# Node ordering for the two edge groups: inverting the rank permutation on chip with one-hot matmuls instead of a scatter through DRAM

A Trainium2 kernel in Tile, reviewed for correctness before it was run.

## The reference

~~~python
import numpy as np
import jax
import jax.numpy as jnp
def _softmax(x, axis=-1):
    return jax.nn.softmax(x, axis=axis)
def _gelu(x):
    return jax.nn.gelu(x, approximate=True)
def _silu(x):
    return jax.nn.silu(x)
def _sigmoid(x):
    return jax.nn.sigmoid(x)
def _layernorm(x, axis=-1, eps=1e-05):
    m = jnp.mean(x, axis=axis, keepdims=True)
    v = jnp.var(x, axis=axis, keepdims=True)
    return (x - m) / jnp.sqrt(v + eps)
def _scatter_add(tgt, idx, src, axis=0):
    return tgt.at[idx].add(src)
def _segment_sum(src, seg, n):
    return jax.ops.segment_sum(src, seg, n)
kernel_name = 'mk_gnn_preln_d1_gnn_r8_e85c33'
def setup_inputs(seed: int=0):
    np.random.seed(seed)
    _w = jnp.asarray
    def _rec_inputs():
        import jax
        import jax.numpy as jnp
        _gk = jax.random.key(seed)
        x = -6.415e-05 + 1 * jax.random.normal(jax.random.fold_in(_gk, 1), (1250, 1024), jnp.float32)
        src = jax.random.randint(jax.random.fold_in(_gk, 2), (20000,), 0, 1250, jnp.int32)
        dst = jax.random.randint(jax.random.fold_in(_gk, 3), (20000,), 0, 1250, jnp.int32)
        _o = jnp.argsort(dst, stable=True)
        src = src[_o]
        dst = dst[_o]
        edge_type_8 = jax.random.randint(jax.random.fold_in(_gk, 12), (20000,), 0, 8, jnp.int32)
        return (x, src, dst, edge_type_8)
    x, src, dst, edge_type_8 = _rec_inputs()
    def _L0_gnn_setup():
        import jax, jax.numpy as jnp
        import numpy as np
        N, D, R, E = (1250, 1024, 8, 10000)
        def _rgcn(x, edge_index, edge_type, weight, root, bias):
            src, dst = (edge_index[0], edge_index[1])
            msgs = x[src]
            out = x @ root + bias
            n = x.shape[0]
            for r in range(weight.shape[0]):
                mask = (edge_type == r).astype(x.dtype)
                sums = jax.ops.segment_sum(msgs * mask[:, None], dst, num_segments=n)
                cnt = jax.ops.segment_sum(mask, dst, num_segments=n)
                mean = sums / jnp.maximum(cnt, 1.0)[:, None]
                out = out + mean @ weight[r]
            return out
        key = jax.random.key(seed)
        ks = jax.random.split(key, 8)
        s = 1.0 / np.sqrt(D)
        x = jax.random.normal(ks[0], (N, D), dtype=jnp.float32)
        edge_index = jax.random.randint(ks[1], (2, E), 0, N, dtype=jnp.int64)
        edge_type = jax.random.randint(ks[2], (E,), 0, R, dtype=jnp.int64)
        weight = jax.random.normal(ks[3], (R, D, D), dtype=jnp.float32) * s
        root = jax.random.normal(ks[4], (D, D), dtype=jnp.float32) * s
        bias = jnp.zeros((D,), dtype=jnp.float32)
        w_gate = jax.random.normal(ks[5], (2 * D, D), dtype=jnp.float32) * (1.0 / np.sqrt(2 * D))
        b_gate = jnp.zeros((D,), dtype=jnp.float32)
        return {'x': x, 'edge_index': edge_index, 'edge_type': edge_type, 'weight': weight, 'root': root, 'bias': bias, 'w_gate': w_gate, 'b_gate': b_gate}
    _L0_gnn_all = _L0_gnn_setup()
    _L0_gnn_in = {k: v for k, v in _L0_gnn_all.items() if k in ('weight', 'root', 'bias', 'w_gate', 'b_gate')}
    del _L0_gnn_all
    return {'x': x, 'src': src, 'dst': dst, 'edge_type_8': edge_type_8, 'L0_gnn_weight': _L0_gnn_in['weight'], 'L0_gnn_root': _L0_gnn_in['root'], 'L0_gnn_bias': _L0_gnn_in['bias'], 'L0_gnn_w_gate': _L0_gnn_in['w_gate'], 'L0_gnn_b_gate': _L0_gnn_in['b_gate']}
def reference(x, src, dst, edge_type_8, L0_gnn_weight, L0_gnn_root, L0_gnn_bias, L0_gnn_w_gate, L0_gnn_b_gate):
    import jax
    import jax.numpy as jnp
    def _L0_gnn_ref(x, edge_index, edge_type, weight, root, bias, w_gate, b_gate):
        import jax, jax.numpy as jnp
        import numpy as np
        N, D, R, E = (1250, 1024, 8, 10000)
        def _rgcn(x, edge_index, edge_type, weight, root, bias):
            src, dst = (edge_index[0], edge_index[1])
            msgs = x[src]
            out = x @ root + bias
            n = x.shape[0]
            for r in range(weight.shape[0]):
                mask = (edge_type == r).astype(x.dtype)
                sums = jax.ops.segment_sum(msgs * mask[:, None], dst, num_segments=n)
                cnt = jax.ops.segment_sum(mask, dst, num_segments=n)
                mean = sums / jnp.maximum(cnt, 1.0)[:, None]
                out = out + mean @ weight[r]
            return out
        u = _rgcn(x, edge_index, edge_type, weight, root, bias)
        z = jnp.concatenate([u, x], axis=1) @ w_gate + b_gate
        h = jnp.tanh(u) * z + x * (1.0 - z)
        return h
    edge_index = jnp.stack([src, dst])
    h = jnp.maximum(_layernorm(x, axis=-1), 0.0)
    x = x + _L0_gnn_ref(h, edge_index, edge_type_8, L0_gnn_weight, L0_gnn_root, L0_gnn_bias, L0_gnn_w_gate, L0_gnn_b_gate)
    return x
_drawn_inputs = setup_inputs
def setup_inputs(seed=0):
    import zlib
    import numpy as np
    out = dict(_drawn_inputs(seed))
    spreads = {'L0_gnn_bias': (0.0, 0.1), 'L0_gnn_b_gate': (0.0, 0.1)}
    factors = {}
    for name, (base, spread) in spreads.items():
        noise = np.random.default_rng([zlib.crc32(name.encode()), seed]).standard_normal(out[name].shape)
        drawn = base * np.exp(spread * noise) if base else spread * noise
        out[name] = jnp.asarray(drawn.astype(out[name].dtype))
    for name, factor in factors.items():
        out[name] = (out[name] * factor).astype(out[name].dtype)
    return out
~~~

## The kernel before

This version passed the check below.

Parts that the change does not touch are left out, as marked.

~~~python
from contextlib import ExitStack
from itertools import zip_longest
import concourse.bass as bass
import concourse.tile as tile
from concourse import mybir
from concourse.masks import make_identity
from concourse._compat import with_exitstack
F32 = mybir.dt.float32
BF16 = mybir.dt.bfloat16
I32 = mybir.dt.int32
I16 = mybir.dt.int16
U16 = mybir.dt.uint16
AF = mybir.ActivationFunctionType
OP = mybir.AluOpType
AX = mybir.AxisListType
EPS = 1e-5
@with_exitstack
def tile_rgcn_highway(
    ctx: ExitStack,
    tc: tile.TileContext,
    x: bass.AP,
    src: bass.AP,
# ... lines 23 to 28 left out
    b_gate: bass.AP,
    out: bass.AP,
):
    nc = tc.nc
# ... lines 33 to 35 left out
    P = 128
    N, D = x.shape
    R = weight.shape[0]
    E = src.shape[0]
    KC = D // P
    KQ = KC // 2
    Q = D // 2
    H = Q // 2
    ND = -(-N // P)
    NP = ND // 2
    NCH = -(-E // P)
    EL = E - (P - 1) * NCH
    G = 2
    R0 = (0, 5, R)
    K = ((28, 14, 13, 12, 11, 10, 9, 8, 7, 6), (20, 10, 8, 7, 7, 6, 5, 5, 4, 3))
    INDEXED = 3
    LAST = R + 1
    CALLS = 5
    BEGIN = (5, 3)
    CHANGE = (8, 3)
    REGULAR = ((1, 5), (1, 3, 5))
    LOADED = (3,)
    SHARE = (9, 11, 9, 11, 9, 11, 10)
    GATE = 6
    U_LATER = range(4, 9)
    HR_LATER = 3
    SLOTS = max(max(k) for k in K)
    MORE = 4
    KEYS = ND * P
    NHI = G * ND
    FAR = 1 << 20
    CG = 4
    WIN = 64
    BEFORE = -4000
    GOT = 5
    UB = 4
    LATE = 4
    IDLE = 12
    A11, A12, A22, S1, S2, S3, S4 = range(7)
    A21 = S3
    ORDER = (A11, A12, S2, S3, S1, S4, A22)
    no_wait = mybir.DependencyQuery.ANY_SYNC
    def nrows(d):
        return min(P, N - d * P)
    def block(d):
        return slice(d * P, d * P + nrows(d))
    const = ctx.enter_context(tc.tile_pool(name="const", bufs=1))
    keep = ctx.enter_context(tc.tile_pool(name="keep", bufs=1))
    wpool = ctx.enter_context(tc.tile_pool(name="wpool", bufs=1))
    rows = ctx.enter_context(tc.tile_pool(name="rows", bufs=4))
    dram = ctx.enter_context(tc.tile_pool(name="dram", bufs=1, space=bass.MemoryType.DRAM))
    psum = ctx.enter_context(tc.tile_pool(name="psum", bufs=1, space=bass.MemoryType.PSUM))
    h_dram = dram.tile([N, D], F32, name="h_dram")
    u_dram = [dram.tile([N, D], F32, name=f"u_dram{g}") for g in range(G - 1)]
    hr_dram = dram.tile([N, D], F32, name="hr_dram")
    z_dram = dram.tile([N, D], F32, name="z_dram")
    codes_dram = dram.tile([WIN + NCH * P], I16, name="codes_dram")
    y = [dram.tile([(R0[g + 1] - R0[g]) * N, D], F32, name=f"y{g}") for g in range(G)]
    table = dram.tile([G * KEYS * SLOTS, 1], I32, name="table")
    table_more = dram.tile([G * KEYS * MORE, 1], I32, name="table_more")
    edges_dram = dram.tile([3, P, NCH], F32, name="edges_dram")
    lefts_dram = dram.tile([7, P, KQ * Q], F32, name="lefts_dram")
    val_dram = dram.tile([G, KEYS], F32, name="val_dram")
    node_dram = [dram.tile([KEYS, 1], I32, name=f"node_dram{g}") for g in range(G)]
    def bank():
        return psum.tile([P, 512], F32, name="ps", bufs=4)
    def touch(b):
        of = ident.bitcast(BF16)[:, :P]
        nc.tensor.matmul(b.rearrange("p (c k) -> p c k", c=CG), of,
                         of[:, None, :].to_broadcast([P, CG, P]), start=True, stop=True)
    def sum_bank(name="ps_n"):
        return psum.tile([P, CG, P], F32, name=name, bufs=1).rearrange("p c k -> p (c k)")
    def lead():
        return psum.tile([P, 512], F32, name="ps_b", bufs=2)
    wbuf = [wpool.tile([P, KQ, Q], F32, name=f"w{i}") for i in range(9)]
    class Factors:
        def __init__(self, w, old=None):
            self.w, self.old = w, old
        def load(self, i, j, to, queue=None, k=slice(0, KQ)):
            (queue or nc.sync).dma_start(to[:, k], self.w[i * Q + k.start * P:i * Q + k.stop * P,
                                             j * Q:(j + 1) * Q]
                            .rearrange("(k p) n -> p k n", p=P))
# ... lines 118 to 206 left out
    def kind(m, n, between):
# ... lines 208 to 219 left out
        def call(k):
# ... lines 221 to 224 left out
            between(k)
        def add(p, a, b, fresh=False, last=True):
            for k in range(a.shape[1]):
                nc.tensor.matmul(p, a[:, k], b[:, k], start=(fresh and k == 0),
# ... lines 229 to 350 left out
    def quarter_rows():
        t = [rows.tile([P, D], F32, name="row") for _ in range(4)]
# ... lines 353 to 376 left out
    def beside_kind(m, n, k):
# ... lines 378 to 399 left out
        elif (n, k) == (6, 3):
            gate.make_t3()
    def transposed(aop, part, of, n, relu=False, home=None):
        for half, to in enumerate(((A11, A12), (A21, A22))[part]):
            p = (home(half) if home else bank()).rearrange("p (k f) -> p k f", k=KQ)
# ... lines 405 to 438 left out
    def product(aop, w, to, between=lambda j: None, last=None, pieces=1, second=None, third=None,
# ... lines 440 to 442 left out
        step = [0]
        def add(b, i, fresh=False, at=slice(0, Q), ks=range(KQ)):
            for k in ks:
                nc.tensor.matmul(b[:, at], aop[:, i, k, :], w.of[i][:, k, at],
# ... lines 447 to 490 left out
        if lone:
# ... lines 492 to 494 left out
            p2(a)
        elif not third:
            p3()
            d = p7()
            if not second:
                p2()
        else:
# ... lines 502 to 515 left out
        else:
            for j in reversed(range(pieces)):
                at = slice(j * Q // pieces, (j + 1) * Q // pieces)
                b = bank()
                add(b, A22, True, at)
                last(b[:, at], at.start, d[:, at])
        if not lone:
            done()
    mats = [weight[r] for r in range(R)] + [root, w_gate[D:, :], w_gate[:D, :]]
    ROOT = R
    NM = len(mats)
    fac = [Factors(w) for w in mats]
    at_call = [0, 0, 0]
    def step(s, i, between=lambda j: None, second=None):
        if s > 0:
            kind(matrix_of(s), i, between)
            return
        t = [rows.tile([P, D], F32, name="row") for _ in range(2)]
        def beside(j):
            at_call[:] = 0, i, j
            m = matrix_of(1)
            to = {(2, 3): "a", (3, 3): "c", (NP - 1, 2): "b", (NP - 1, 3): "d"}.get((i, j))
# ... lines 538 to 543 left out
        for part in range(2):
            put(s, i, part, None, t[part])
    steps = iter([(0, i) for i in range(NP)] +
                 [(s, n) for s in range(1, NM - 1) for n in range(7)])
    ident = const.tile([P, P], F32, name="ident")
    make_identity(nc, ident)
    touch(sum_bank())
    for _ in range(IDLE - 1):
        nc.tensor.matmul(bank()[:, :P], ident, ident, start=True, stop=True)
    eps = const.tile([P, 1], F32, name="eps")
    nc.gpsimd.memset(eps, EPS)
    node = const.tile([P, G, ND], I32, name="node")
    node_key = const.tile([P, G, ND], I32, name="node_key")
    idx = const.tile([P, G, ND, SLOTS], I32, name="idx")
    rcp = const.tile([P, ND, R], F32, name="rcp")
    w_of = const.tile([P, G, ND, SLOTS], F32, name="w_of")
    most = const.tile([P, 3], F32, name="most")
    ids = const.tile([P, ND], I32, name="ids")
    pos_i = const.tile([P, G, ND], I32, name="pos_i")
    n_pass = const.tile([1, 1], I32, name="n_pass")
    n_over = const.tile([1, 1], I32, name="n_over")
    n_any = const.tile([1, 1], I32, name="n_any")
    n_far = const.tile([1, 1], I32, name="n_far")
    apart = const.tile([P, 1], F32, name="apart")
    h_all = keep.tile([P, NP, 7, KQ, P], F32, name="h_all")
    h_op = [h_all[:, i] for i in range(NP)]
    def rows_of(to, of, at, op=OP.bypass):
        nc.gpsimd.indirect_dma_start(
            out=to, out_offset=None, in_=of,
            in_offset=bass.IndirectOffsetOnAxis(ap=at, axis=0), compute_op=op)
    def rests():
        for _ in range(3):
            nc.gpsimd.memset(apart, 0.0)
    def to_rows(of, frm, at, group, op=OP.bypass):
        nc.gpsimd.memset(apart, 0.0)
        ins = nc.gpsimd.indirect_dma_start(
            out=of, out_offset=bass.IndirectOffsetOnAxis(ap=at, axis=0), in_=frm, in_offset=None,
            compute_op=op)
        tc.declare_no_dep(ins.ins, query=no_wait, group=group, reason="rows differ")
        tc.add_to_no_dep_group(group, ins.ins)
    def slot_rows(g, of, to):
        for d in range(ND):
            rows_of(to[:, d, :], of, node_key[:, g, d:d + 1])
    def slot_weights(g, at, w, t, drc):
        n = at.shape[2]
        for r in range(R0[g], R0[g + 1]):
            by, to = rcp[:, :, r], w
            if r > R0[g]:
                by, to = drc, t
                nc.vector.tensor_sub(drc, rcp[:, :, r], rcp[:, :, r - 1])
            nc.vector.scalar_tensor_tensor(to, at, float((r - R0[g]) * N),
                                           by[:, :, None].to_broadcast([P, ND, n]),
                                           op0=OP.is_ge, op1=OP.mult)
            if r > R0[g]:
                nc.vector.tensor_add(w, w, t)
                yield
        nc.vector.scalar_tensor_tensor(w, at, float(FAR), w, op0=OP.is_lt, op1=OP.mult)
    def slot_counts(g, at, t, cum, to):
        n = R0[g + 1] - R0[g]
        nc.vector.memset(cum[:, :, 0:1], float(at.shape[2]))
        for r in range(1, n + 1):
            nc.vector.tensor_single_scalar(t, at, float(r * N), op=OP.is_ge)
            nc.vector.reduce_sum(cum[:, :, r:r + 1], t, axis=AX.X)
            yield
        nc.vector.tensor_sub(to[:, :, R0[g]:R0[g + 1]], cum[:, :, :n], cum[:, :, 1:n + 1])
    table_rows = table.rearrange("(k s) o -> k (s o)", s=SLOTS)
    more_rows = table_more.rearrange("(k s) o -> k (s o)", s=MORE)
    def rows_and_weights(g):
        for d in range(ND):
            ins = nc.gpsimd.indirect_dma_start(
                out=node_dram[g][:, :],
                out_offset=bass.IndirectOffsetOnAxis(ap=pos_i[:, g, d:d + 1], axis=0),
                in_=ids[:, d:d + 1], in_offset=None,
                bounds_check=KEYS - 1, oob_is_err=False)
            tc.declare_no_dep(ins.ins, query=no_wait, group="nodes", reason="places differ")
            tc.add_to_no_dep_group("nodes", ins.ins)
            rests()
            if d % 2:
                yield
        yield
        nc.gpsimd.dma_start(node[:, g, :], node_dram[g].rearrange("(d p) o -> p (d o)", p=P))
        yield
        yield
        nc.gpsimd.tensor_single_scalar(node_key[:, g, :], node[:, g, :], g * KEYS, op=OP.add)
        for d in range(ND):
            rows_of(idx[:, g, d, :], table_rows, node_key[:, g, d:d + 1])
            if d % 2:
                yield
    def sliding(t, o, m):
        of = t[:, o:o + NCH]
        return bass.AP(of.tensor, of.offset, [of.ap[0], (1, m), of.ap[1]])
    def ranks(codes, own, to, same, more, add=False):
        m = same.shape[1]
        own = own[:, None, :].to_broadcast([P, m, NCH])
        for o in range(0, WIN, m):
            nc.vector.tensor_tensor(more if o else same, sliding(codes, o, m), own,
                                    op=OP.is_equal)
            if o:
                nc.vector.tensor_add(same, same, more)
            yield
        while m > 2:
            m //= 2
            nc.vector.tensor_add(same[:, :m], same[:, :m], same[:, m:2 * m])
        if add:
            nc.vector.tensor_add(to, to, same[:, 0])
            nc.vector.tensor_add(to, to, same[:, 1])
# ... lines 650 to 652 left out
    def out_of_order(codes, a, b):
        nc.vector.tensor_sub(a, codes[:, WIN:], codes[:, WIN - 1:WIN + NCH - 1])
        nc.vector.tensor_sub(b, codes[:, WIN:], codes[:, :NCH])
        nc.vector.scalar_tensor_tensor(a, a, 3.0, b, op0=OP.add, op1=OP.min)
        nc.vector.tensor_reduce(most[:, 2:3], a, axis=AX.X, op=OP.min)
        nc.vector.tensor_single_scalar(most[:, 2:3], most[:, 2:3], 1.5, op=OP.is_lt)
    def places_of(key, rank, to, t):
        nc.vector.scalar_tensor_tensor(t, key, float(SLOTS), rank, op0=OP.mult, op1=OP.add)
        nc.vector.tensor_scalar(to, rank, float(SLOTS), float(FAR), op0=OP.is_ge, op1=OP.mult)
        nc.vector.tensor_add(to, to, t)
    def to_table(row_col, at_i, c):
        ins = nc.gpsimd.indirect_dma_start(
            out=table[:, :],
            out_offset=bass.IndirectOffsetOnAxis(ap=at_i[:, c:c + 1], axis=0),
            in_=row_col[:, c:c + 1], in_offset=None,
            bounds_check=G * KEYS * SLOTS - 1, oob_is_err=False)
        tc.declare_no_dep(ins.ins, query=no_wait, group="scatter", reason="each edge has its own slot")
        tc.add_to_no_dep_group("scatter", ins.ins)
        rests()
    def of_nodes(in_table, is_edge, runs, val, ids_f):
        nc.vector.tensor_single_scalar(is_edge, in_table, float(FAR), op=OP.is_lt)
        nc.vector.reduce_sum(runs, is_edge, axis=AX.X)
        nc.vector.tensor_single_scalar(val, runs, 2048.0, op=OP.mult)
        val3 = val.rearrange("p (g d) -> p g d", g=G)
        nc.vector.tensor_sub(val3, val3, ids_f[:, None, :].to_broadcast([P, G, ND]))
        nc.gpsimd.dma_start(val_dram.rearrange("g (p d) -> p g d", p=P), val3)
    def larger(of, val, one, junk, to):
        n = of.shape[-1]
        nc.vector.scalar_tensor_tensor(junk[:, :n], of, val, one.to_broadcast([P, n]),
                                       op0=OP.is_gt, op1=OP.mult, accum_out=to)
    room_all = keep.tile([P, 4 * H + 4 * P], F32, name="inner")
    ys_room = [room_all[:, k * Q:(k + 1) * Q] for k in range(2)]
    with ExitStack() as early:
        ix1 = early.enter_context(tc.tile_pool(name="ix1", bufs=1))
        xpool = early.enter_context(tc.tile_pool(name="xpool", bufs=3))
        first_part = early.enter_context(ExitStack())
        def load_x(i, part, t=None, pieces=1):
            d = i + part * NP
            n = nrows(d)
            if t is None:
                t = xpool.tile([P, D], F32, name="xt")
# ... lines 694 to 699 left out
        class Normed:
            def __init__(self, d, xt, ht):
                self.d, self.n, self.xt, self.ht = d, nrows(d), xt, ht
                self.st = xpool.tile([P, 2, 6], F32, name="st")
                self.mv, self.sd, self.rs, self.less = [
                    xpool.tile([P, w], F32, name=name)
# ... lines 706 to 752 left out
        warm = xpool.tile([P, 1], F32, name="warm")
# ... lines 754 to 763 left out
        ix0 = first_part.enter_context(tc.tile_pool(name="ix0", bufs=1))
        far = ix0.tile([P, G * ND * SLOTS // 4], I32, name="far")
        nc.gpsimd.memset(far, FAR)
        ed = {}
        for name, of, pad in (("dst", dst, 2 * KEYS), ("typ", etype, R), ("src", src, 0)):
            t = ix0.tile([P, NCH], I32, name=f"e_{name}")
# ... lines 770 to 802 left out
        key_col = ix1.tile([P, NCH], F32, name="key_col")
        row_col = ix1.tile([P, NCH], I32, name="row_col")
        rank = ix1.tile([P, NCH], F32, name="rank")
        at_i = ix1.tile([P, NCH], I32, name="at_i")
        ids_f = ix1.tile([P, ND], F32, name="ids_f")
        runs = ix1.tile([P, NHI], F32, name="runs")
        codes = ix1.tile([P, WIN + NCH], I16, name="codes")
        def columns():
            for _ in range(3):
                yield
            late = ix0.tile([P, NCH], F32, name="late")
            nc.vector.tensor_single_scalar(late, ed["typ"], float(R0[1]), op=OP.is_ge)
            for g in range(2, G):
                nc.vector.scalar_tensor_tensor(late, ed["typ"], float(R0[g]), late,
                                               op0=OP.is_ge, op1=OP.add)
            nc.gpsimd.memset(codes[:, :WIN], BEFORE)
            nc.vector.scalar_tensor_tensor(codes[:, WIN:], ed["dst"], 4.0, late,
                                           op0=OP.mult, op1=OP.add)
            nc.sync.dma_start(codes_dram[None, :WIN], codes[:1, :WIN])
            nc.sync.dma_start(codes_dram[WIN:].rearrange("(p c) -> p c", c=NCH), codes[:, WIN:])
            nc.sync.dma_start(codes[:, :WIN],
                              codes_dram[:P * NCH].rearrange("(p c) -> p c", c=NCH)[:, :WIN])
            yield
            nc.vector.scalar_tensor_tensor(key_col, late, float(KEYS), ed["dst"],
                                           op0=OP.mult, op1=OP.add)
            row = ix0.tile([P, NCH], F32, name="row")
            nc.vector.scalar_tensor_tensor(row, ed["typ"], float(N), ed["src"],
                                           op0=OP.mult, op1=OP.add)
            for g in range(1, G):
                nc.vector.tensor_scalar(late, ed["typ"], float(R0[g]),
                                        float((R0[g - 1] - R0[g]) * N),
                                        op0=OP.is_ge, op1=OP.mult)
                nc.vector.tensor_add(row_col if g == G - 1 else row, row, late)
            nc.gpsimd.iota(ids, pattern=[[P, ND]], base=0, channel_multiplier=1)
            nc.vector.tensor_copy(ids_f, ids)
            yield
            yield
            same, more = [ix0.tile([P, WIN // 4, NCH], BF16, name=name) for name in ("same", "more")]
            yield from ranks(codes, codes[:, WIN:], rank, same, more)
            out_of_order(codes, late, row)
            yield
            yield
            yield
            nc.vector.reduce_max(most[:, 0:1], rank, axis=AX.X)
            nc.vector.scalar_tensor_tensor(row, most[:, 2:3].to_broadcast([P, NCH]), float(SLOTS),
                                           rank, op0=OP.mult, op1=OP.add)
            places_of(key_col, row, at_i, late)
            yield
# ... lines 851 to 858 left out
        def order():
            with tc.tile_pool(name="sort", bufs=1) as sp:
                val = sp.tile([P, NHI], F32, name="val")
                pos = sp.tile([P, NHI], F32, name="pos")
                one = sp.tile([P, 1], F32, name="one")
                nc.vector.memset(one, 1.0)
                in_table = sp.tile([P, NHI, SLOTS], I32, name="in_table")
                nc.gpsimd.dma_start(in_table, table.rearrange("(b p s) o -> p b (s o)", p=P, s=SLOTS))
                for _ in range(3):
                    yield
                of_nodes(in_table, sp.tile([P, NHI, SLOTS], F32, name="is_edge"), runs, val, ids_f)
                v_bc = sp.tile([P, G, KEYS], F32, name="v_bc")
                nc.gpsimd.dma_start(v_bc.rearrange("p g k -> p (g k)"),
                                  val_dram.rearrange("(o g) k -> o (g k)", o=1)
                                  .to_broadcast([P, G * KEYS]))
                for _ in range(4):
                    yield
                junk = sp.tile([P, KEYS], BF16, name="junk")
                for g in range(G):
                    for d in range(ND):
                        c = g * ND + d
                        larger(v_bc[:, g, :], val[:, c:c + 1], one, junk, pos[:, c:c + 1])
                        yield
                    nc.vector.tensor_copy(pos_i[:, g, :], pos[:, g * ND:(g + 1) * ND])
                    for _ in rows_and_weights(g):
                        pass
                for _ in range(3):
                    yield
        HEAVY = True
        def turn(i, blocks, second, *of):
            def flat(t):
                return t.rearrange("p a k f -> p (a k f)")
            to, of = (room_all[:, :D], flat(second)), [flat(t) for t in of]
            for part in range(2):
                b = blocks[part]
                in_halves(b.ht, b.n, of[part])
                turned(of[part], to[part])
                yield
            for part in range(2):
                whole_again(h_op[i], part, to[part], blocks[part].n)
                yield
        def norms():
            for _ in range(3):
                yield
# ... lines 903 to 962 left out
            for part in range(2):
                ht = xpool.tile([P, D], F32, name="xt") if part else \
# ... lines 965 to 983 left out
        def index():
            yield from columns()
            first_part.close()
            yield from scatters()
            yield from order()
        def norms_and_index():
            later = index()
            for heavy in norms():
                if not heavy:
                    next(later)
                yield
            yield from later
        todo = norms_and_index()
        going = [True]
        while going[0]:
            s, i = next(steps)
            def on(j):
# ... lines 1001 to 1003 left out
    with ExitStack() as edges_part:
        gpool = edges_part.enter_context(tc.tile_pool(name="gpool", bufs=GOT))
        upool = edges_part.enter_context(tc.tile_pool(name="upool", bufs=UB))
        small = edges_part.enter_context(tc.tile_pool(name="small", bufs=1))
        drc = small.tile([P, ND], F32, name="drc")
        fresh = [GOT]
        def got():
            t = gpool.tile([P, D], F32, name="got")
# ... lines 1012 to 1015 left out
        def weights(g):
            t_w = got()[:, :ND * SLOTS].rearrange("p (d k) -> p d k", k=SLOTS)
            yield from slot_weights(g, idx[:, g], w_of[:, g], t_w, drc)
        def counts(g):
            t = got()
            yield from slot_counts(
                g, idx[:, g], t[:, :ND * SLOTS].rearrange("p (d k) -> p d k", k=SLOTS),
                t[:, ND * SLOTS:ND * (SLOTS + R + 1)].rearrange("p (d r) -> p d r", r=R + 1), rcp)
        def as_reciprocals():
            nc.vector.tensor_scalar_max(rcp, rcp, 1.0)
            nc.vector.reciprocal(rcp, rcp)
        def add_slot(u, g, d, k, at, w):
            n = nrows(d)
            t = got()
            nc.gpsimd.indirect_dma_start(
                out=t[:n], out_offset=None, in_=y[g][:, :],
                in_offset=bass.IndirectOffsetOnAxis(ap=at[:n, d, k:k + 1], axis=0),
                bounds_check=y[g].shape[0] - 1, oob_is_err=False)
            w = w[:n, d, k:k + 1]
            nc.vector.scalar_tensor_tensor(u[:n], t[:n], w, u[:n], op0=OP.mult, op1=OP.add)
        us = {}
        def new_u(d, g=0):
            if g == G - 1 and d in U_LATER:
                return h_op[d - U_LATER[0]][:, :2].rearrange("p a k f -> p (a k f)")
            return upool.tile([P, D], F32, name="u")
        def first_u(g, d):
            n = nrows(d)
            u = new_u(d, g)
            if g == 0:
                nc.sync.dma_start(u[:n], bias[None, :].to_broadcast([n, D]))
            else:
                rows_of(u[:n], u_dram[g - 1][:, :], node[:n, g, d:d + 1])
            return u
        def edges(g, to, late=0, more={}, lag=GOT, ring=True):
            blocks = range(ND)
            starts = [late + sum(K[g][:d]) for d in range(ND + 1)]
            leaves = [starts[d + 1] - 1 + lag for d in blocks]
            reads = [max(-1, starts[d] - (9 if d in more else 5),
                         leaves[d - UB] if ring and d >= UB else -1) for d in blocks]
            u, then = {}, {}
            for t in range(-1, leaves[-1] + 4):
                for d in blocks:
# ... lines 1058 to 1064 left out
                for d in blocks:
                    if t == reads[d]:
                        u[d] = first_u(g, d)
                    if d in more and t == starts[d] - 4:
                        more[d](d, u[d])
                yield
        def u_back(g):
            def to(d, u):
                n = nrows(d)
                to_rows(u_dram[g][:, :], u[:n], node[:n, g, d:d + 1], f"u{g}")
            return to
        def spread(e, total, of):
            def share(s, n):
                return SHARE[n] if s <= LAST else GATE
            parts = sum(share(*a) * (CALLS if a[0] <= LAST else 7) for a in of)
            said = [0, 0]
            def between(k):
                said[0] += share(*at_call[:2])
                while said[1] < min(total, -(-total * said[0] // parts)):
                    next(e, None)
                    said[1] += 1
                if said[0] >= parts:
                    for _ in e:
                        pass
            return between
        def kinds(first, end):
            return [(a, b) for a in range(first[0], NM) for b in range(7 if a <= LAST else NP)
                    if first <= (a, b) < end]
        def passes_needed():
            far_k = got()[:, :NHI]
            nc.vector.memset(far_k, 0.0)
            for g in range(G):
                for d in range(ND):
                    if K[g][d] < SLOTS:
                        nc.vector.reduce_max(far_k[:, g * ND + d:g * ND + d + 1],
                                             w_of[:, g, d, K[g][d]:], axis=AX.X)
            nc.vector.reduce_max(most[:, 1:2], far_k, axis=AX.X)
            for _ in range(30):
                yield
            while at_call[1:] != [6, 2]:
                yield
            beyond = const.tile([1, 1], F32, name="beyond")
            largest((most[:, 1:2], beyond))
            nc.vector.tensor_single_scalar(beyond, beyond, 0.0, op=OP.is_gt)
            beyond_i = const.tile([1, 1], I32, name="beyond_i")
# ... lines 1110 to 1120 left out
        def passes_over(*more):
            top = const.tile([1, 1], F32, name="top")
# ... lines 1123 to 1125 left out
        def any_over():
            bad = const.tile([1, 1], F32, name="bad")
# ... lines 1128 to 1157 left out
        class Passes:
# ... lines 1159 to 1179 left out
            def to_table(self):
                under, where, done = self.under, self.where, self.done
                nc.gpsimd.dma_start(table_more.rearrange("(p f) o -> p (f o)", p=P), self.far_more)
                nc.vector.tensor_single_scalar(under, done, 0.0, op=OP.is_lt)
                nc.vector.tensor_single_scalar(where, done, float(MORE), op=OP.is_ge)
                nc.vector.tensor_add(under, under, where)
                nc.vector.scalar_tensor_tensor(where, self.key_col, float(MORE), done,
                                               op0=OP.mult, op1=OP.add)
                nc.vector.scalar_tensor_tensor(where, under, float(FAR), where,
                                               op0=OP.mult, op1=OP.add)
                nc.vector.tensor_scalar_max(self.where_i, where, 0.0)
                for c in range(NCH):
                    nc.gpsimd.indirect_dma_start(
                        out=table_more[:, :],
                        out_offset=bass.IndirectOffsetOnAxis(ap=self.where_i[:, c:c + 1], axis=0),
                        in_=self.row_col[:, c:c + 1], in_offset=None,
                        bounds_check=G * KEYS * MORE - 1, oob_is_err=False)
            def next(self):
                nc.vector.tensor_single_scalar(self.done, self.done, float(-MORE), op=OP.add)
        def far_ranks():
            t = got()
            key, row, rank, at, tmp = [t[:, k * NCH:(k + 1) * NCH] for k in range(5)]
            win = t[:, 5 * NCH:].bitcast(I16)[:, :WIN + NCH]
            same, more = [got()[:, :4 * NCH].bitcast(BF16).rearrange("p (m c) -> p m c", c=NCH)
                          for _ in range(2)]
            own = got()[:, :NCH].bitcast(I16)[:, :NCH]
            for k, to in enumerate((key, row, rank)):
                nc.gpsimd.dma_start(to, edges_dram[k])
            first = codes_dram[:P * NCH].rearrange("(p c) -> p c", c=NCH)
            nc.gpsimd.dma_start(own, codes_dram[WIN:].rearrange("(p c) -> p c", c=NCH))
            with tc.For_i(0, -(-E // WIN), 1):
# ... lines 1211 to 1217 left out
                nc.gpsimd.dma_start(win[P - 1:, NCH:], codes_dram[None, P * NCH:])
                for _ in ranks(win, own, rank, same, more, True):
                    pass
            nc.gpsimd.dma_start(edges_dram[2], rank)
            nc.vector.reduce_max(most[:, 0:1], rank, axis=AX.X)
            places_of(key, rank, at.bitcast(I32), tmp)
            far = got()[:, :G * ND * SLOTS // 4].bitcast(I32)
            nc.gpsimd.memset(far, FAR)
            for of in table.rearrange("(a p f) o -> a p (f o)", a=4, p=P):
                nc.gpsimd.dma_start(of, far)
            for c in range(NCH):
                to_table(row.bitcast(I32), at.bitcast(I32), c)
        def order_again():
            sizes = (NHI, NHI, NHI, ND, 1, 1)
            t = got()
            runs, val, pos, ids_f, one, part = [
                t[:, sum(sizes[:k]):sum(sizes[:k + 1])] for k in range(len(sizes))]
            nc.vector.tensor_copy(ids_f, ids)
            nc.vector.memset(one, 1.0)
            in_table, is_edge = [
                got()[:, :NHI * SLOTS].rearrange("p (b s) -> p b s", s=SLOTS) for _ in range(2)]
            in_table = in_table.bitcast(I32)
            nc.gpsimd.dma_start(in_table, table.rearrange("(b p s) o -> p b (s o)", p=P, s=SLOTS))
            of_nodes(in_table, is_edge, runs, val, ids_f)
            v_bc, junk = got()[:, :KEYS // 2], got().bitcast(BF16)
            for g in range(G):
                for half in range(2):
                    at = slice(half * KEYS // 2, (half + 1) * KEYS // 2)
                    nc.gpsimd.dma_start(v_bc, val_dram[g:g + 1, at].to_broadcast([P, KEYS // 2]))
                    for c in range(g * ND, (g + 1) * ND):
                        to = pos[:, c:c + 1]
                        larger(v_bc, val[:, c:c + 1], one, junk, part if half else to)
                        if half:
                            nc.vector.tensor_add(to, to, part)
                nc.vector.tensor_copy(pos_i[:, g, :], pos[:, g * ND:(g + 1) * ND])
                for _ in rows_and_weights(g):
                    pass
        def counts_over():
            def load(of):
                return nc.values_load(
                    of[0:1, 0:1], min_val=0, max_val=E // MORE,
                    skip_runtime_bounds_check_because="no more passes than edges")
            with tc.If(load(n_any) > 0):
                with tc.If(load(n_far) > 0):
                    far_ranks()
                    order_again()
                    for g in range(G):
                        for _ in counts(g):
                            pass
                    passes_over()
                over = load(n_over)
                with tc.If(over > 0):
                    p = Passes()
                    with tc.For_i(0, over, 1):
                        p.to_table()
                        for g in range(G):
                            slot_rows(g, more_rows, p.at)
                            for _ in slot_counts(g, p.at, p.t, p.cum, p.more):
                                pass
                        nc.vector.tensor_add(rcp, rcp, p.more)
                        p.next()
        ready = beside_group()
        def on(j):
            next(ready, None)
        while (s, i) != BEGIN:
            step(s, i, on)
            s, i = next(steps)
            if (s, i) == (BEGIN[0], BEGIN[1] - 1):
                for _ in ready:
                    pass
                counts_over()
                ready = weights_of_groups()
# ... lines 1290 to 1300 left out
        with tc.If(passes > 0):
            def further(g, d, ks, at, w):
                n = nrows(d)
                u = upool.tile([P, D], F32, name="u")
                rows_of(u[:n], u_dram[-1][:, :], node[:n, g, d:d + 1])
                for k in ks:
                    add_slot(u, g, d, k, at, w)
                nc.gpsimd.indirect_dma_start(
                    out=u_dram[-1][:, :],
                    out_offset=bass.IndirectOffsetOnAxis(ap=node[:n, g, d:d + 1], axis=0),
                    in_=u[:n], in_offset=None)
            for g in range(G):
                for d in range(ND):
# ... lines 1314 to 1325 left out
        LG = G - 1
# ... lines 1327 to 1343 left out
        PIECES = ((2, Q), (4, H), (4, 0))
        piece_at = small.tile([P, len(PIECES)], I32, name="piece_at")
# ... lines 1346 to 1417 left out
        for i in range(NP):
            t = [rows.tile([P, D], F32, name="row") for _ in range(2)]
            def finish(part, of, c0, parts=(True, True)):
                d = 2 * i + part
                n = nrows(d)
# ... lines 1423 to 1476 left out
_INS = ["x", "src", "dst", "edge_type_8", "L0_gnn_weight", "L0_gnn_root", "L0_gnn_bias",
        "L0_gnn_w_gate", "L0_gnn_b_gate"]
def kernel(**inputs):
# ... lines 1480 to 1484 left out
    for name in _INS:
        a = _np.ascontiguousarray(inputs[name])
        arrays[f"in_{name}_dram"] = a
        args.append(nc.dram_tensor(f"in_{name}_dram", a.shape, mybir.dt.from_np(a.dtype),
                                   kind="ExternalInput").ap())
    args.append(nc.dram_tensor("out_0_dram", inputs["x"].shape, F32, kind="ExternalOutput").ap())
# ... lines 1491 to 1495 left out
~~~

## The change

The kernel needs, for each group, the node that stands at each place when nodes are sorted by edge count. The old code scattered node ids into `node_dram` with ten indirect DMAs per group and read the result back. The new `nodes_in_order` splits each place into `hi` and `lo`. It builds one-hot bf16 operands and lets TensorE accumulate the partition part and the block part of the id in one PSUM bank, so the DRAM round trip and its waits go away. The main path and the fallback `order_again` share the helper.

~~~diff
--- before.py
+++ after.py
@@ -95,9 +95,8 @@
     table_more = dram.tile([G * KEYS * MORE, 1], I32, name="table_more")
     edges_dram = dram.tile([3, P, NCH], F32, name="edges_dram")
     lefts_dram = dram.tile([7, P, KQ * Q], F32, name="lefts_dram")
     val_dram = dram.tile([G, KEYS], F32, name="val_dram")
-    node_dram = [dram.tile([KEYS, 1], I32, name=f"node_dram{g}") for g in range(G)]
     def bank():
         return psum.tile([P, 512], F32, name="ps", bufs=4)
     def touch(b):
         of = ident.bitcast(BF16)[:, :P]
@@ -558,9 +557,8 @@
     rcp = const.tile([P, ND, R], F32, name="rcp")
     w_of = const.tile([P, G, ND, SLOTS], F32, name="w_of")
     most = const.tile([P, 3], F32, name="most")
     ids = const.tile([P, ND], I32, name="ids")
-    pos_i = const.tile([P, G, ND], I32, name="pos_i")
     n_pass = const.tile([1, 1], I32, name="n_pass")
     n_over = const.tile([1, 1], I32, name="n_over")
     n_any = const.tile([1, 1], I32, name="n_any")
     n_far = const.tile([1, 1], I32, name="n_far")
@@ -607,29 +605,39 @@
             yield
         nc.vector.tensor_sub(to[:, :, R0[g]:R0[g + 1]], cum[:, :, :n], cum[:, :, 1:n + 1])
     table_rows = table.rearrange("(k s) o -> k (s o)", s=SLOTS)
     more_rows = table_more.rearrange("(k s) o -> k (s o)", s=MORE)
-    def rows_and_weights(g):
-        for d in range(ND):
-            ins = nc.gpsimd.indirect_dma_start(
-                out=node_dram[g][:, :],
-                out_offset=bass.IndirectOffsetOnAxis(ap=pos_i[:, g, d:d + 1], axis=0),
-                in_=ids[:, d:d + 1], in_offset=None,
-                bounds_check=KEYS - 1, oob_is_err=False)
-            tc.declare_no_dep(ins.ins, query=no_wait, group="nodes", reason="places differ")
-            tc.add_to_no_dep_group("nodes", ins.ins)
-            rests()
-            if d % 2:
-                yield
+    def nodes_in_order(g, pos, a, b, small, now=False):
+        a = a[:, :KEYS].rearrange("p (c q) -> p c q", q=P)
+        b = b[:, :2 * ND * ND].rearrange("p (c d) -> p c d", d=2 * ND)
+        many = small[:, :P].bitcast(I16)[:, :P]
+        hi_i, lo, hi, block = [small[:, P + k * ND:P + (k + 1) * ND] for k in range(4)]
+        hi_i, lo, hi = hi_i.bitcast(I32), lo.bitcast(I16)[:, :ND], hi.bitcast(I16)[:, :ND]
+        nc.gpsimd.iota(many, pattern=[[1, P]], base=0, channel_multiplier=0)
+        nc.vector.tensor_copy(block, many[:, :ND])
+        nc.vector.tensor_copy(hi_i, pos)
+        nc.vector.tensor_single_scalar(hi_i, hi_i, 7, op=OP.arith_shift_right)
+        nc.vector.tensor_copy(hi, hi_i)
+        nc.vector.scalar_tensor_tensor(lo, hi_i, float(-P), pos, op0=OP.mult, op1=OP.add)
+        nc.vector.tensor_tensor(a, lo[:, :, None].to_broadcast([P, ND, P]),
+                                many[:, None, :].to_broadcast([P, ND, P]), op=OP.is_equal)
+        nc.vector.tensor_tensor(b[:, :, :ND], hi[:, :, None].to_broadcast([P, ND, ND]),
+                                many[:, None, :ND].to_broadcast([P, ND, ND]), op=OP.is_equal)
+        nc.vector.tensor_tensor(b[:, :, ND:], b[:, :, :ND],
+                                block[:, :, None].to_broadcast([P, ND, ND]), op=OP.mult)
+        nc.vector.tensor_scalar(b[:, :, :ND], b[:, :, :ND], ids_f[:, :1], None, op0=OP.mult)
         yield
-        nc.gpsimd.dma_start(node[:, g, :], node_dram[g].rearrange("(d p) o -> p (d o)", p=P))
-        yield
-        yield
-        nc.gpsimd.tensor_single_scalar(node_key[:, g, :], node[:, g, :], g * KEYS, op=OP.add)
+        while not now and at_call[2] != 2:
+            yield
+        p = sum_bank("ps_q")
+        for c in range(ND):
+            nc.tensor.matmul(p[:, :2 * ND], a[:, c], b[:, c], start=(c == 0), stop=(c == ND - 1))
+        nc.vector.tensor_copy(lo_f := small[:, P + 4 * ND:P + 5 * ND], p[:, :ND])
+        nc.vector.scalar_tensor_tensor(node[:, g, :], p[:, ND:2 * ND], float(P), lo_f,
+                                       op0=OP.mult, op1=OP.add)
+        nc.vector.tensor_single_scalar(node_key[:, g, :], node[:, g, :], g * KEYS, op=OP.add)
         for d in range(ND):
             rows_of(idx[:, g, d, :], table_rows, node_key[:, g, d:d + 1])
-            if d % 2:
-                yield
     def sliding(t, o, m):
         of = t[:, o:o + NCH]
         return bass.AP(of.tensor, of.offset, [of.ap[0], (1, m), of.ap[1]])
     def ranks(codes, own, to, same, more, add=False):
@@ -878,11 +886,11 @@
                     for d in range(ND):
                         c = g * ND + d
                         larger(v_bc[:, g, :], val[:, c:c + 1], one, junk, pos[:, c:c + 1])
                         yield
-                    nc.vector.tensor_copy(pos_i[:, g, :], pos[:, g * ND:(g + 1) * ND])
-                    for _ in rows_and_weights(g):
-                        pass
+                    yield from nodes_in_order(g, pos[:, g * ND:(g + 1) * ND], junk,
+                                              sp.tile([P, 2 * ND * ND], BF16, name="b"),
+                                              sp.tile([P, P + 5 * ND], F32, name="small"))
                 for _ in range(3):
                     yield
         HEAVY = True
         def turn(i, blocks, second, *of):
@@ -1035,8 +1043,9 @@
             nc.vector.scalar_tensor_tensor(u[:n], t[:n], w, u[:n], op0=OP.mult, op1=OP.add)
         us = {}
         def new_u(d, g=0):
             if g == G - 1 and d in U_LATER:
+                assert at_call >= [LAST, 2, 0]
                 return h_op[d - U_LATER[0]][:, :2].rearrange("p a k f -> p (a k f)")
             return upool.tile([P, D], F32, name="u")
         def first_u(g, d):
             n = nrows(d)
@@ -1248,10 +1257,10 @@
                         to = pos[:, c:c + 1]
                         larger(v_bc, val[:, c:c + 1], one, junk, part if half else to)
                         if half:
                             nc.vector.tensor_add(to, to, part)
-                nc.vector.tensor_copy(pos_i[:, g, :], pos[:, g * ND:(g + 1) * ND])
-                for _ in rows_and_weights(g):
+                for _ in nodes_in_order(g, pos[:, g * ND:(g + 1) * ND], junk,
+                                        got().bitcast(BF16), got(), True):
                     pass
         def counts_over():
             def load(of):
                 return nc.values_load(
~~~

## The check

The check is the build for the chip, then a run in the instruction-level simulator with its race detector on. The run must end, and the outputs must be finite and agree with the reference within bounds. The ways it can end:

A. it passes
B. a data race: two accesses to the same memory (SBUF, PSUM or DRAM) that nothing orders, a PSUM bank conflict among them
C. a semaphore race: a wait that different increments can meet, or an increment or clear that is not ordered with a wait and can change what the wait sees
D. deadlock or hang: instructions wait on each other for ever, whether the build finds the cycle, the simulator stops, or the run times out
E. NaN or inf turns up in an output or on the way
F. wrong values: finite, but they differ from the reference by more than the check allows
G. a read of memory that was never written or still holds another tile's data, or an access out of bounds
H. the build refuses the kernel: no space, an operand or instruction that the hardware rules do not allow, or a check of the builder such as low-precision accumulation
I. the chip stops the program with an error

## The review, before the run

**Algebra: safe.** `ids[p, d]` is `d*128 + p`, and `pos` is a permutation of 0..1279 because `val = runs*2048 - id` has no ties. `a[p,c,q]` is 1 where `lo == q`. `b` carries p in columns 0–9 and c in columns 10–19, each masked by `hi == d`. The ten matmuls give p and c of the node at place `d*128+q`, and `node = 128*c + p` matches the old `"(d p) o -> p (d o)"` layout.

**Numerics: safe.** Each output has one nonzero product. Values up to 127 are exact in bf16, and ids and keys stay below 2^24.

**Views: safe.** In `small`, `many` lies inside columns 0–127. `hi_i`, `lo`, `hi`, `block` and `lo_f` take 128–177 without overlap, and the main-path tile has exactly 178 columns. `b` needs 200 columns and `a` needs 1280. The local name `block` hides the outer function only inside the helper.

**PSUM.** One group opens with `start=(c == 0)`, and 20 columns fit one bank. The final VectorE op has a single PSUM input, as the Trainium skill's PSUM page requires. Shown tags use 4+2+1 banks, so `ps_q` fits as the eighth if no further tag exists in the hidden lines. The main path waits for `at_call[2] == 2`; the fallback passes `now=True` and skips that guard.

**Main-path order: safe.** `junk` is rewritten by `larger` for group 1 after the group 0 matmuls are emitted, so the WAR is tracked. `b` and `small` have one slot each and are used strictly in turn. The two tiles add about 1.1 KB per partition to the sort pool, which appears to fit.

**Slots in the fallback: safe by count.** `order_again` keeps `t`, `v_bc` and `junk` live. The slots of `in_table` and `is_edge` go to `b` and `small`, which makes five of `GOT = 5`.

**Smaller doubts.** The I16 `iota` could meet a builder dtype rule. The new waits add a few calls per group before `BEGIN`. The new `assert at_call >= [LAST, 2, 0]` seems to hold by the pacing estimate.

**Least trusted place: `ids_f[:, :1]` inside `nodes_in_order`.** The helper takes `pos`, `a`, `b` and `small` as arguments, but not `ids_f`. The name therefore resolves to the outer function's `ids_f = ix1.tile([P, ND], F32, name="ids_f")`. `order_again` binds its own local `ids_f` from `t` and fills it with `nc.vector.tensor_copy(ids_f, ids)`, but that local is invisible to the helper.

`ix1` belongs to `with ExitStack() as early:`, which has closed before `with ExitStack() as edges_part:` opens. `counts_over()` is always traced, so the instruction in `order_again` that reads the closed pool's tile is always recorded. That the far branch would not run on sorted edges (about 16 per node against a window of 64) does not remove it from the build.

A tile's release depends on all its accessors. The release of `ids_f` now waits for an instruction inside the `n_any`/`n_far` blocks.

SBUF is nearly full. `h_all` (71,680 B), `wbuf` (73,728), `rows` (16,384), `inner` (6,144) and the constants take about 174 KB of about 208 KiB. `gpool` and `upool` need 36,864 more, so they must reuse the space of `ix1`.

The first `got()` tiles thus wait for `ids_f`'s release. That release waits for the If block, and the If block waits for counts and for `got()` tiles. This is a cycle that the scheduler should find at build. A direct refusal of a closed pool's tile is the alternative. If neither happens, the branch is not taken and the run passes.

Passing `ids_f` as an argument, or using `ids[:, :1]` from `const`, would remove the problem.

Chances: A 0.16, B 0.03, C 0.01, D 0.43, E 0.01, F 0.03, G 0.07, H 0.25, I 0.01.

Forecast: D

## The result

The version deadlocked.

~~~text
DeadlockException: Deadlock detected!
  line 1500, in kernel: with tile.TileContext(nc) as tc:
~~~

## The repair

A later version passed the same check. Against the failing version:

~~~diff
--- before.py
+++ after.py
@@ -600,19 +600,19 @@
         n = R0[g + 1] - R0[g]
         nc.vector.memset(cum[:, :, 0:1], float(at.shape[2]))
         for r in range(1, n + 1):
             nc.vector.tensor_single_scalar(t, at, float(r * N), op=OP.is_ge)
             nc.vector.reduce_sum(cum[:, :, r:r + 1], t, axis=AX.X)
             yield
         nc.vector.tensor_sub(to[:, :, R0[g]:R0[g + 1]], cum[:, :, :n], cum[:, :, 1:n + 1])
     table_rows = table.rearrange("(k s) o -> k (s o)", s=SLOTS)
     more_rows = table_more.rearrange("(k s) o -> k (s o)", s=MORE)
-    def nodes_in_order(g, pos, a, b, small, now=False):
+    def nodes_in_order(g, pos, ids_f, a, b, small, now=False):
         a = a[:, :KEYS].rearrange("p (c q) -> p c q", q=P)
         b = b[:, :2 * ND * ND].rearrange("p (c d) -> p c d", d=2 * ND)
         many = small[:, :P].bitcast(I16)[:, :P]
         hi_i, lo, hi, block = [small[:, P + k * ND:P + (k + 1) * ND] for k in range(4)]
         hi_i, lo, hi = hi_i.bitcast(I32), lo.bitcast(I16)[:, :ND], hi.bitcast(I16)[:, :ND]
         nc.gpsimd.iota(many, pattern=[[1, P]], base=0, channel_multiplier=0)
         nc.vector.tensor_copy(block, many[:, :ND])
         nc.vector.tensor_copy(hi_i, pos)
         nc.vector.tensor_single_scalar(hi_i, hi_i, 7, op=OP.arith_shift_right)
@@ -881,19 +881,19 @@
                                   .to_broadcast([P, G * KEYS]))
                 for _ in range(4):
                     yield
                 junk = sp.tile([P, KEYS], BF16, name="junk")
                 for g in range(G):
                     for d in range(ND):
                         c = g * ND + d
                         larger(v_bc[:, g, :], val[:, c:c + 1], one, junk, pos[:, c:c + 1])
                         yield
-                    yield from nodes_in_order(g, pos[:, g * ND:(g + 1) * ND], junk,
+                    yield from nodes_in_order(g, pos[:, g * ND:(g + 1) * ND], ids_f, junk,
                                               sp.tile([P, 2 * ND * ND], BF16, name="b"),
                                               sp.tile([P, P + 5 * ND], F32, name="small"))
                 for _ in range(3):
                     yield
         HEAVY = True
         def turn(i, blocks, second, *of):
             def flat(t):
                 return t.rearrange("p a k f -> p (a k f)")
             to, of = (room_all[:, :D], flat(second)), [flat(t) for t in of]
@@ -1252,19 +1252,19 @@
             for g in range(G):
                 for half in range(2):
                     at = slice(half * KEYS // 2, (half + 1) * KEYS // 2)
                     nc.gpsimd.dma_start(v_bc, val_dram[g:g + 1, at].to_broadcast([P, KEYS // 2]))
                     for c in range(g * ND, (g + 1) * ND):
                         to = pos[:, c:c + 1]
                         larger(v_bc, val[:, c:c + 1], one, junk, part if half else to)
                         if half:
                             nc.vector.tensor_add(to, to, part)
-                for _ in nodes_in_order(g, pos[:, g * ND:(g + 1) * ND], junk,
+                for _ in nodes_in_order(g, pos[:, g * ND:(g + 1) * ND], ids_f, junk,
                                         got().bitcast(BF16), got(), True):
                     pass
         def counts_over():
             def load(of):
                 return nc.values_load(
                     of[0:1, 0:1], min_val=0, max_val=E // MORE,
                     skip_runtime_bounds_check_because="no more passes than edges")
             with tc.If(load(n_any) > 0):
                 with tc.If(load(n_far) > 0):
~~~

## Which parts matter

Each of these was run through the same check:

- only the part of the repair at lines 890 to 890 (from `yield from nodes_in_order(g, pos[:, g * ND:(g + 1) * ND], junk,`) of the failing version: was refused by the build ("IndexError: slice (None, Some(1280), None) for dimension 1 is out of range [0, 10] for [128, 10] /   line 1003, in norms_and_index: yield from later /   line 996, in index: yield from order()")
- the repair without its part at lines 609 to 609 (from `def nodes_in_order(g, pos, a, b, small, now=False):`) of the failing version: was refused by the build ("IndexError: slice (None, Some(1280), None) for dimension 1 is out of range [0, 10] for [128, 10] /   line 1003, in norms_and_index: yield from later /   line 996, in index: yield from order()")

## Why

**The fault.** `nodes_in_order` multiplies by `ids_f[:, :1]`, but `ids_f` is not one of its arguments. The helper is defined in the outer function, so the name resolves to the tile made by `ids_f = ix1.tile([P, ND], F32, name="ids_f")`. `order_again` builds its own `ids_f` as a slice of `t = got()` and fills it with `nc.vector.tensor_copy(ids_f, ids)`. That local is invisible to the helper. The fallback's call therefore reads the `ix1` tile.

Before the change this could not happen. `rows_and_weights` took its ids from `ids`, a tile of the `const` pool, and `of_nodes` received its `ids_f` as a parameter.

**The order in the code.**
1. `columns()` writes the `ix1` tile and `order()` reads it, both inside `with ExitStack() as early:`.
2. `early` closes.
3. `with ExitStack() as edges_part:` opens `gpool`, `upool` and `small`.
4. `counts_over()` is traced. Under two nested `tc.If`, `far_ranks()` takes `got()` tiles, then `order_again()` takes more, and then the helper issues `nc.vector.tensor_scalar(b[:, :, :ND], b[:, :, :ND], ids_f[:, :1], None, op0=OP.mult)`.

A tile's release depends on all its accessors, so the release of `ids_f` moves from step 1 to the end of step 4.

**The cycle.** On this reading the waiter is a first write to a tile of the new pools, earlier in the code than the helper's read. It needs bytes that the old `ix1` tile still holds. The holder, `ids_f`, is freed only after the later read. That read needs `b` and `pos`, which are `got()` tiles, and everything traced before it in the same block. Each side waits for the other. The scheduler reports this on leaving `with tile.TileContext(nc) as tc:`, the only line the message names. Whether the branch would be taken at run time plays no part.

**Why the bytes meet.** The printed `const`, `h_all`, `wbuf`, `rows` and `inner` tiles come to 173,500 B per partition. `gpool` and `upool` add 36,864 B, and the printed `ix1` tiles 3,074 B. Together they exceed the limit of about 208 KiB by a few hundred bytes, so on these figures the new pools, which open after `early` has closed, would not fit beside `ix1`. The limit is approximate and some allocations are not printed, so this is supporting arithmetic and not proof.

**The repair.** It makes `ids_f` a parameter and passes it at both calls. On the main path the argument is the same `ix1` tile as before, so that edit changes no instruction. The call in `order_again` now passes the slice of `t`, a live `gpool` tile. The last access to the `ix1` tile is again before `early` closes. This cures the fault: the stale dependency no longer exists, and the value is the same because both copies come from `ids`.

The two part runs fail with the same `IndexError`, because the call in `order()` then passes `ids_f` in the position of `a`. They show that this call cannot change without the signature. They do not isolate the call in `order_again`; its role rests on the main-path argument being unchanged.

**Not settled.** Which tile of which pool sits over `ids_f` is not shown, nor which write the scheduler found blocked. Using `ids[:, :1]` in the helper would also avoid the `ix1` tile (not run).

## On a chip

The build stops before there is a program, so this version has nothing to run on a chip. This rests on the tool message; nothing shown says what the chip would do with such a kernel.

## The review in hindsight

The review was right, and the step that decided it was resolving the free name: the local in `order_again` "is invisible to the helper". It then set the scope of `ix1` against the place where `counts_over()` is traced. It also saw that a branch not taken at run time still counts at build, and it named the argument that the repair adds.

One step was thinner than it reads: `gpool` and `upool` "must reuse the space of `ix1`". Its own figures, about 174 KB plus 36,864 B, come to about 211 KB, which is under the limit of about 208 KiB (about 212,800 B). The size of `ix1` was not added. Four tiles of 157 four-byte columns, `codes`, `runs` and `ids_f` make 3,074 B, which just tips the sum over. The result and the repair agree with the conclusion, but the printed sum alone did not reach it.

## What to carry to other kernels

When code moves into a helper shared by two phases, list every name the helper uses that is neither an argument nor local, and check which pool each tile belongs to. A caller's local of the same name does not reach a helper defined outside that caller. One read of a closed pool's tile holds that tile's bytes until the read, even in a fallback branch. If tiles that the read itself depends on wait for those bytes, the build ends in a deadlock whose message may name only the `TileContext` line.
